# A change to a kernel

A Trainium2 kernel in Tile for eight cores. Each change is traced through the code before it is run; then its result is given, and at the end why.

## The inputs

From the reference program:

~~~python
kernel_name = 'mk_hybrid_d1_jaxref_r8_1bcb6a'
~~~

The reference program's inputs, by name, type and shape, before any split over the cores:

~~~text
L0_attn_a_hidden_states: bfloat16 [4, 512, 256]
L0_attn_a_Wq: bfloat16 [256, 256]
L0_attn_a_bq: bfloat16 [256]
L0_attn_a_Wk: bfloat16 [256, 256]
L0_attn_a_bk: bfloat16 [256]
L0_attn_a_Wv: bfloat16 [256, 256]
L0_attn_a_bv: bfloat16 [256]
L0_attn_a_Wo: bfloat16 [256, 256]
L0_attn_a_bo: bfloat16 [256]
L0_attn_a_latent_keys: bfloat16 [64, 256]
L0_attn_b_Wq: bfloat16 [256, 256]
L0_attn_b_Wk: bfloat16 [256, 256]
L0_attn_b_Wv: bfloat16 [256, 256]
L0_attn_b_Wo: bfloat16 [256, 256]
L0_attn_b_Wg1: bfloat16 [8, 256]
L0_attn_b_Wg2: bfloat16 [256, 8]
L0_attn_b_o_norm_weight: bfloat16 [8]
L0_ffn_Wsh_up: bfloat16 [2, 256, 128]
L0_ffn_Wsh_down: bfloat16 [2, 128, 256]
L0_ffn_Wrt_up: bfloat16 [16, 256, 128]
L0_ffn_Wrt_down: bfloat16 [16, 128, 256]
L0_ffn_W_router: bfloat16 [256, 16]
~~~

## The kernel

This version passes the check below.

~~~python
import math
import numpy as np
import ml_dtypes
import concourse.bass as bass
from concourse import mybir
from concourse.replica_groups import get_cc_xor_peer_info
F32 = mybir.dt.float32
BF16 = mybir.dt.bfloat16
F16 = mybir.dt.float16
ALU = mybir.AluOpType
ACTF = mybir.ActivationFunctionType
AX = mybir.AxisListType
BIG = 1e30
MASK16 = 60000.0
SAFE = 28.0
N_EXP = 16
PTW = 768
OFF_A, OFF_B = 64, 576
Q_LO = (0, 64, 128, 192)
def input_shard_spec():
    return {"L0_attn_a_hidden_states": (("core_a", "core_b"), None, None)}
def _parity_tables():
    inv = 1.0 / 10000.0 ** (np.arange(0, 8, 2, dtype=np.float32) / np.float32(8))
    fut = np.zeros((2, 128, 2, 128), np.float32)
    rot = np.zeros((2, 128, 6, 16), np.float32)
    r = np.arange(128)
    def cs(chunk):
        pos = (chunk * 32 + r % 32).astype(np.float32)
        f = pos[:, None] * inv[None, :].astype(np.float32)
        c, s = np.cos(f), np.sin(f)
        return np.concatenate([c, c, -s, s], 1)
    for p in range(2):
        for t in range(2):
            chunk = 2 * (4 * t + r // 32) + p
            rot[p, :, t] = cs(chunk) * np.float32(1.0 / math.sqrt(8))
            for n in range(16):
                b, w = n // 4, n % 4
                kc = 2 * (2 * b + w % 2) + (p if w < 2 else 1 - p)
                fut[p, n, t] = np.where(kc == chunk, BIG, np.where(kc > chunk, -BIG, 0.0))
        for b in range(4):
            w = r // 32
            rot[p, :, 2 + b] = cs(2 * (2 * b + w % 2) + np.where(w < 2, p, 1 - p))
    return fut.reshape(2, 128, 256).astype(ml_dtypes.bfloat16), rot.reshape(2, 128, 96).astype(np.float16)
def _const_tables():
    r = np.arange(128)
    ident = np.eye(128, dtype=np.float32)
    tri = np.where(np.arange(64)[None, :] >= (r % 64)[:, None], 3.0e38, 0.0)
    ind = (r[:, None] // 32 == np.arange(4)[None, :]) / 32.0
    m8 = (r[:, None] // 16 == np.arange(8)[None, :]) * 1.0
    m16 = (r[:, None] // 8 == np.arange(16)[None, :]) * 1.0
    kc = np.zeros((128, 4, 24), np.float32)
    for b in range(4):
        kc[r, b, 4 * b + r // 32] = -MASK16
        kc[:, b, 16] = 256.0
    e0 = np.zeros((128, 128), np.float32)
    e0[0] = 1.0
    rsc = np.where((r % 32 >= 8) & (r % 32 < 24), MASK16, 1.0).astype(np.float32)[:, None]
    t16 = np.concatenate([ident, ind, kc.reshape(128, 96), e0], 1).astype(np.float16)
    pick = (r[:, None] == (np.arange(256) % 16)[None, :]) * 1.0
    tb = np.concatenate([ident, tri, m8, m16, pick], 1).astype(ml_dtypes.bfloat16)
    causal = np.zeros((128, 2, 512), np.float32)
    for t in range(2):
        for q in range(128):
            i = 4 * t + q // 32
            c0 = 128 * (i // 2) + 32 * (i % 2)
            causal[q, t, c0 + q % 32 + 1:c0 + 32] = -BIG
    return t16, tb, rsc, causal.astype(ml_dtypes.bfloat16)
def kernel(tc, ins, outs):
    from contextlib import ExitStack
    nc = tc.nc
    with ExitStack() as es:
        _body(tc, nc, ins, outs[0], es)
def _body(tc, nc, ins, out, es):
    V, S, G, T = nc.vector, nc.scalar, nc.gpsimd, nc.tensor
    W = {k.replace("L0_", ""): v for k, v in ins.items()}
    cpool = es.enter_context(tc.sbuf_pool(name="const", bufs=1))
    wpool = es.enter_context(tc.sbuf_pool(name="work", bufs=2))
    spool = es.enter_context(tc.sbuf_pool(name="small", bufs=4))
    mpool = es.enter_context(tc.sbuf_pool(name="mid", bufs=4))
    psum = es.enter_context(tc.psum_pool(name="psum", bufs=6))
    pacc = es.enter_context(tc.psum_pool(name="pacc", bufs=1))
    ET = mybir.EngineType
    def ct(shape, dt=BF16, name=None):
        return cpool.tile(shape, dt, name=name)
    def ps(shape, dt=F32, name="ps"):
        return psum.tile(shape, dt, tag="ps", name=name)
    prep_n = [0]
    def ps2(shape, dt=F32, name="psp"):
        prep_n[0] ^= 1
        return pacc.tile(shape, dt, tag=f"acc{prep_n[0]}", name=name)
    xown = ct([128, 2, 256], F16, name="xown")
    xpar = ct([128, 2, 256], F16, name="xpar")
    xkv = ct([128, 2, 4, 2, 64], F16, name="xkv")
    gath = [nc.dram_tensor(f"gathered{t}", [4, 256, 256], BF16) for t in range(2)]
    gview = [g.rearrange("b (i q s) d -> b q i s d", i=4, q=2, s=32) for g in gath]
    rank = nc.sync.snap(nc.sync.partition_id())
    par = nc.sync.snap(rank % 2)
    xin = ct([128, 2, 256], name="xin")
    xsrc = W["attn_a_hidden_states"][0].rearrange("(t i q s) d -> q t i s d", t=2, i=4, q=2, s=32)
    for t in range(2):
        nc.sync.dma_start(
            out=xin[:, t, :],
            in_=xsrc[bass.ds(par, 1), t].rearrange("q i s d -> (q i) s d"),
        )
    t16_np, tb_np, rsc_np, causal_np = _const_tables()
    fut_np, rot_np = _parity_tables()
    tb_d = nc.inline_tensor(tb_np, name="const_bf16")
    t16_d = nc.inline_tensor(t16_np, name="const_f16")
    rsc_d = nc.inline_tensor(rsc_np, name="const_f32")
    fut_d = nc.inline_tensor(fut_np, name="future_tables")
    rot_d = nc.inline_tensor(rot_np, name="rope_tables")
    tb = ct([128, tb_np.shape[1]], name="tb")
    t16 = ct([128, t16_np.shape[1]], F16, name="t16")
    rsc = ct([128, 1], F32, name="rsc")
    fut = ct([128, 2, 128], name="fut")
    rot = ct([128, 96], F16, name="rot")
    lat = ct([64, 256], name="lat")
    ident, tri, m8, m16, pick = tb[:, 0:128], tb[:, 128:192], tb[:, 192:200], tb[:, 200:216], tb[:, 216:472]
    ident16, ind = t16[:, 0:128], t16[:, 128:132]
    kconst = t16[:, 132:228].rearrange("p (b c) -> p b c", b=4)
    e0 = t16[:, 228:356]
    def load2(name, eng):
        t = ct([128, 2, 256], name="w_" + name)
        eng.dma_start(out=t[:], in_=W[name].rearrange("(t p) f -> p t f", p=128))
        return t
    nc.scalar.dma_start(out=tb[:], in_=tb_d[:])
    nc.scalar.dma_start(out=lat[:], in_=W["attn_a_latent_keys"][:, :])
    wq_a = load2("attn_a_Wq", nc.scalar)
    wo_a = load2("attn_a_Wo", nc.scalar)
    nc.sync.dma_start(out=t16[:], in_=t16_d[:])
    bqv = ct([128, 2, 2], name="bqv")
    nc.sync.dma_start(out=bqv[:, 0, :], in_=W["attn_a_bq"].rearrange("(t p) -> p t", p=128))
    wv_a = load2("attn_a_Wv", nc.sync)
    nc.sync.dma_start(out=bqv[:, 1, :], in_=W["attn_a_bv"].rearrange("(t p) -> p t", p=128))
    bo = ct([1, 256], name="bo")
    nc.sync.dma_start(out=bo[:], in_=W["attn_a_bo"].rearrange("(o f) -> o f", o=1))
    wr = ct([128, 2, 16], name="wr")
    nc.sync.dma_start(out=wr[:], in_=W["ffn_W_router"].rearrange("(p k) e -> p k e", k=2))
    wup = ct([128, 18, 2, 128], name="wup")
    wdn = ct([128, 18, 256], name="wdn")
    nc.sync.dma_start(out=wup[:, 0:2], in_=W["ffn_Wsh_up"].rearrange("e (p k) d -> p e k d", k=2))
    nc.sync.dma_start(out=wdn[:, 0:2], in_=W["ffn_Wsh_down"].rearrange("e p h -> p e h"))
    wq_b = load2("attn_b_Wq", nc.sync)
    wk_b = load2("attn_b_Wk", nc.sync)
    wv_b = load2("attn_b_Wv", nc.sync)
    wo_b = load2("attn_b_Wo", nc.sync)
    wg1 = ct([8, 256], name="wg1")
    nc.sync.dma_start(out=wg1[:], in_=W["attn_b_Wg1"][:, :])
    wg2 = ct([128, 2, 8], name="wg2")
    nc.sync.dma_start(out=wg2[:], in_=W["attn_b_Wg2"].rearrange("(t p) r -> p t r", p=128))
    for q in range(2):
        sl = slice(8 * q, 8 * q + 8)
        nc.sync.dma_start(out=wup[:, 2 + 8 * q:10 + 8 * q], in_=W["ffn_Wrt_up"][sl].rearrange("e (p k) d -> p e k d", k=2))
        nc.sync.dma_start(out=wdn[:, 2 + 8 * q:10 + 8 * q], in_=W["ffn_Wrt_down"][sl].rearrange("e p h -> p e h"))
    nc.sync.dma_start(out=rsc[:], in_=rsc_d[:])
    nc.sync.dma_start(out=fut[:], in_=fut_d[bass.ds(par, 1)].rearrange("q p (t c) -> (q p) t c", t=2))
    nc.sync.dma_start(out=rot[:], in_=rot_d[bass.ds(par, 1)].rearrange("q p f -> (q p) f"))
    causal_d = nc.inline_tensor(causal_np, name="causal_table")
    causal = ct([128, 2, 512], name="causal")
    nc.sync.dma_start(out=causal[:], in_=causal_d[:])
    onorm = ct([128, 8], name="onorm")
    nc.sync.dma_start(out=onorm[:], in_=W["attn_b_o_norm_weight"][:].partition_broadcast(128))
    cc = es.enter_context(tc.collective(replica_groups=[list(range(8))], shared_outs=[xpar[:], gath[0][:], gath[1][:]], sems=3))
    es.enter_context(tc.manual_schedule(engines={ET.PE, ET.Activation, ET.DVE, ET.Pool}))
    mhalf = ct([128, 16], F32, name="mhalf")
    V.memset(mhalf[:], -0.5)
    rows = ct([128, 256], F16, name="rows")
    V.memset(rows[:], 0.0)
    gpad = ct([128, 2, 128], F16, name="gpad")
    V.memset(gpad[:], 0.0)
    Vt = ct([128, 4, 32, 9], name="Vt")
    V.memset(Vt[:, :, :, 8:9], 1.0)
    dummy = ct([128, 1], F32, name="dummy")
    Qt = ct([128, 2, 32, 32], F16, name="Qt")
    Kt = ct([128, 4, 32, 32], F16, name="Kt")
    PT = ct([128, 32, PTW], name="PT")
    G.memset(Qt[:], 0.0)
    def key_consts(bs):
        for b in bs:
            G.tensor_copy(out=Kt[:, b, :, 8:32], in_=kconst[:, b].unsqueeze(1).to_broadcast([128, 32, 24]))
    def kslice(ap, k):
        return ap.rearrange("p (c k) -> p k c", k=2)[:, k]
    def tcols(t):
        return slice(t * 128, (t + 1) * 128)
    class LN:
        def __init__(self, src, t):
            self.src, self.t = src[:, t], t
        def bn(self):
            st = spool.tile([128, 6], F32, name="st")
            self.mv = spool.tile([128, 2], F32, name="mv")
            V.bn_stats(out=st[:], in_=self.src)
            self.st = st
        def fin(self):
            V.bn_aggr(out=self.mv[:], in_=self.st[:])
            self.rs = spool.tile([128, 1], F32, name="rs")
            V.tensor_scalar(out=self.rs[:], in0=self.mv[:, 1:2], scalar1=1e-5, scalar2=None, op0=ALU.add)
            G.tensor_tensor(out=self.rs[:], in0=self.rs[:], in1=mhalf[:, 0:1], op=ALU.pow)
        def stats(self):
            self.bn()
            self.fin()
        def norm(self):
            self.xn = wpool.tile([128, 256], F16, name="xn")
            V.tensor_scalar(
                out=self.xn[:], in0=self.src, scalar1=self.mv[:, 0:1], scalar2=self.rs[:], op0=ALU.subtract, op1=ALU.mult
            )
        def transpose(self):
            self.px = ps([128, 2, 128], F16)
            for k in range(2):
                T.transpose(self.px[:, k], kslice(self.xn[:], k), ident16)
        def put(self, dst):
            self.transpose()
            V.tensor_copy(out=dst, in_=self.px[:])
        def rest(self, dst):
            self.norm()
            self.put(dst)
    S.activation(dummy[:], mhalf[:, 0:1], ACTF.Exp)
    pt = ps([128, 2, 64], BF16)
    for j in range(2):
        T.transpose(pt[:, j], lat[:, j * 128:(j + 1) * 128], ident[0:64, 0:64])
    latT = ct([128, 2, 64], name="latT")
    V.tensor_copy(out=latT[:], in_=pt[:])
    latbd = ct([128, 2, 8, 64], name="latbd")
    for j in range(2):
        (V, G)[j].tensor_tensor(
            out=latbd[:, j],
            in0=latT[:, j].unsqueeze(1).to_broadcast([128, 8, 64]),
            in1=m8.unsqueeze(2).to_broadcast([128, 8, 64]),
            op=ALU.mult,
        )
    x1 = ct([128, 2, 256], F32, name="x1")
    xnT = ct([128, 2, 256], F16, name="xnT1")
    ln = [LN(xin, t) for t in range(2)]
    ln[0].stats()
    G.memset(PT[:, :, 0:64], 0.0)
    amat = ct([128, 2, 1024], F16, name="amat")
    for j in range(2):
        for k in range(2):
            pa = ps([128, 512])
            T.matmul(pa[:], lhsT=kslice(wq_a[:, j], k), rhs=latbd[:, j], start=True, stop=True)
            S.activation(amat[:, k, j * 512:(j + 1) * 512], pa[:], ACTF.Copy, scale=0.25)
    def transpose_w(w, strided, alloc=ps2):
        pw = alloc([128, 2, 256], BF16)
        for a in range(2):
            for o in range(2):
                src = kslice(w[:, o], a) if strided else w[:, o, a * 128:(a + 1) * 128]
                T.transpose(pw[:, a, o * 128:(o + 1) * 128], src, ident)
        return pw
    pwo = transpose_w(wo_a, False)
    woTa = ct([128, 2, 256], name="woTa")
    S.copy(out=woTa[:], in_=pwo[:])
    bqb = ct([128, 2, 128], name="bqb")
    V.tensor_scalar(
        out=bqb[:], in0=bqv[:, 0, :].unsqueeze(2).to_broadcast([128, 2, 128]), scalar1=0.25, scalar2=None, op0=ALU.mult
    )
    ln[0].rest(xnT[:, :, tcols(0)])
    ln[1].stats()
    G.memset(PT[:, :, 512:576], 0.0)
    ln[1].norm()
    w01 = [ct([128, 16, 64], F16, name=f"w01_{t}") for t in range(2)]
    exs = [ct([128, 16, 64], F16, name=f"ex_{t}") for t in range(2)]
    units = [(t, hh) for t in range(2) for hh in range(2)]
    pls, v8s, d4s, rcs = {}, {}, {}, {}
    def logits(t, hh):
        pl = pls[t, hh] = ps([128, 8, 64])
        for k in range(2):
            T.matmul(pl[:], lhsT=xnT[:, k, tcols(t)], rhs=amat[:, k, hh * 512:(hh + 1) * 512], start=(k == 0), stop=False)
        T.matmul(pl[:], lhsT=bqb[:, hh], rhs=latbd[:, hh], start=False, stop=True)
    def maxes(t, hh):
        pl = pls[t, hh]
        v8 = v8s[t, hh] = ct([128, 8, 8], F32, name=f"v8_{t}{hh}")
        for h in range(8):
            V.max(out=v8[:, h], in_=pl[:, h])
        nm = d4s[t, hh, 0] = ct([128, 8], F32, name=f"nm_{t}{hh}")
        V.tensor_scalar(out=nm[:], in0=v8[:, :, 0], scalar1=-1.0, scalar2=None, op0=ALU.mult)
        d4 = d4s[t, hh] = ct([128, 8, 4], F32, name=f"d4_{t}{hh}")
        V.tensor_tensor(out=d4[:], in0=v8[:, :, 0:4], in1=v8[:, :, 0:1].to_broadcast([128, 8, 4]), op=ALU.subtract)
    def exps(t, hh):
        d4, nm = d4s[t, hh], d4s[t, hh, 0]
        S.activation(d4[:], d4[:], ACTF.Exp)
        for h in range(8):
            S.activation(exs[t][:, hh * 8 + h], pls[t, hh][:, h], ACTF.Exp, bias=nm[:, h:h + 1])
    def mask(t, hh):
        hsl = slice(hh * 8, hh * 8 + 8)
        V.tensor_tensor(
            out=w01[t][:, hsl], in0=pls[t, hh][:], in1=v8s[t, hh][:, :, 3:4].to_broadcast([128, 8, 64]), op=ALU.is_ge
        )
        s4 = spool.tile([128, 8], F32, name="s4")
        rc = spool.tile([128, 8], F16, name="rc")
        V.tensor_reduce(out=s4[:], in_=d4s[t, hh][:], axis=AX.X, op=ALU.add)
        with nc.allow_low_precision("softmax weights are kept in fp16"):
            V.reciprocal(out=rc[:], in_=s4[:])
        G.tensor_tensor(
            out=w01[t][:, hsl], in0=w01[t][:, hsl], in1=rc[:].unsqueeze(2).to_broadcast([128, 8, 64]), op=ALU.mult
        )
    def weigh(t, hh):
        hsl = slice(hh * 8, hh * 8 + 8)
        V.tensor_tensor(out=exs[t][:, hsl], in0=exs[t][:, hsl], in1=w01[t][:, hsl], op=ALU.mult)
    wTs = [ct([128, 8, 128], F16, name=f"wT{t}") for t in range(2)]
    def wtrans(t, q):
        pq = ps([128, 4, 128], F16)
        for u in range(4):
            T.transpose(pq[:, u], exs[t][:, (4 * q + u) * 2:(4 * q + u) * 2 + 2, :], ident16)
        return pq
    def wcopy(t, q, pq):
        (S.copy if q == 0 else V.tensor_copy)(out=wTs[t][:, 4 * q:4 * q + 4], in_=pq[:])
    bmat = ct([128, 8, 256], F16, name="bmat")
    cmat = ct([128, 2, 256], F16, name="cmat")
    pos = {}
    def attn_out(t, q):
        if q == 0:
            pos[t] = ps([128, 256])
            for k in range(2):
                T.matmul(pos[t][:], lhsT=xnT[:, k, tcols(t)], rhs=cmat[:, k], start=(k == 0), stop=False)
            T.matmul(pos[t][:], lhsT=e0, rhs=rows[:], start=False, stop=False)
        for kt in range(4 * q, 4 * q + 4):
            T.matmul(pos[t][:], lhsT=wTs[t][:, kt], rhs=bmat[:, kt], start=False, stop=(kt == 7))
        if q:
            V.tensor_tensor(out=x1[:, t], in0=pos[t][:], in1=xin[:, t], op=ALU.add)
    def bpart(kk):
        pb = ps2([128, 2, 256])
        for u in range(2):
            kt = 2 * kk + u
            T.matmul(
                pb[:, u], lhsT=latbd[:, kt // 4, (kt % 4) * 2:(kt % 4) * 2 + 2, :], rhs=woTa[:, kt // 4],
                start=True, stop=True,
            )
        S.copy(out=bmat[:, 2 * kk:2 * kk + 2], in_=pb[:])
    wqg = ct([128, 2, 512], name="wqg")
    wkv = ct([128, 2, 512], name="wkv")
    woTb = ct([128, 2, 256], name="woTb")
    wg2T = ct([8, 256], name="wg2T")
    def prep(w, strided, dst, alloc=ps2):
        pw = transpose_w(w, strided, alloc)
        S.copy(out=dst, in_=pw[:])
    def gate_weights():
        pg = ps([8, 256], BF16)
        for o in range(2):
            T.transpose(pg[:, o * 128:(o + 1) * 128], wg2[:, o], ident)
        S.copy(out=wg2T[:], in_=pg[:])
        pg2 = ps([128, 2, 256])
        for k in range(2):
            T.matmul(pg2[:, k], lhsT=kslice(wg1[:], k), rhs=wg2T[:], start=True, stop=True)
        S.copy(out=wqg[:, :, 256:512], in_=pg2[:])
    def warm(n):
        if n:
            pw = ps([128, 512], name="warm")
            for _ in range(n):
                T.matmul(pw[:, 0:256], lhsT=ident, rhs=wup[:, 2], start=True, stop=True)
    logits(0, 0)
    ln[1].transpose()
    bpart(0)
    bpart(1)
    logits(0, 1)
    maxes(0, 0)
    exps(0, 0)
    V.tensor_copy(out=xnT[:, :, tcols(1)], in_=ln[1].px[:])
    bpart(2)
    bpart(3)
    logits(1, 0)
    maxes(0, 1)
    exps(0, 1)
    logits(1, 1)
    pcm = ps2([128, 2, 256])
    for k in range(2):
        for j in range(2):
            T.matmul(pcm[:, k], lhsT=kslice(wv_a[:, j], k), rhs=woTa[:, j], start=(j == 0), stop=(j == 1))
    S.copy(out=cmat[:], in_=pcm[:])
    pbr = ps2([1, 256])
    for j in range(2):
        T.matmul(pbr[:], lhsT=bqv[:, 1, j:j + 1], rhs=woTa[:, j], start=(j == 0), stop=(j == 1))
    mask(0, 0)
    maxes(1, 0)
    exps(1, 0)
    mask(0, 1)
    key_consts((0, 1))
    weigh(0, 0)
    pq = wtrans(0, 0)
    wcopy(0, 0, pq)
    maxes(1, 1)
    exps(1, 1)
    S.activation(dummy[:], exs[1][:, 15, 0:1], ACTF.Gelu)
    V.tensor_tensor(out=rows[0:1], in0=pbr[:], in1=bo[:], op=ALU.add)
    weigh(0, 1)
    pq = wtrans(0, 1)
    mask(1, 0)
    wcopy(0, 1, pq)
    attn_out(0, 0)
    mask(1, 1)
    key_consts((2, 3))
    weigh(1, 0)
    attn_out(0, 1)
    pq = wtrans(1, 0)
    wcopy(1, 0, pq)
    prep(wq_b, True, wqg[:, :, 0:256])
    ln = [LN(x1, t) for t in range(2)]
    weigh(1, 1)
    pq = wtrans(1, 1)
    wcopy(1, 1, pq)
    ln[0].stats()
    prep(wk_b, True, wkv[:, :, 0:256])
    attn_out(1, 0)
    attn_out(1, 1)
    flag = ct([1, 1], mybir.dt.int32, name="flag")
    bound = {}
    def gram():
        pgr = bound["p"] = ps([128, 4, 128])
        for i in range(4):
            w = (wqg, wkv)[i // 2][:, :, 128 * (i % 2):128 * (i % 2) + 128]
            for k in range(2):
                T.matmul(pgr[:, i], lhsT=w[:, k], rhs=w[:, k], start=(k == 0), stop=(k == 1))
    def row_sums():
        mag = wpool.tile([128, 4, 128], BF16, name="mag")
        S.activation(mag[:], bound["p"][:], ACTF.Abs)
        prs = ps([128, 4, 16])
        for i in range(4):
            T.matmul(prs[:, i], lhsT=mag[:, i], rhs=m16, start=True, stop=True)
        bound["s"] = prs
    def decide():
        prs = bound["s"]
        mx = bound["m"] = spool.tile([128, 2], BF16, name="rowmax")
        V.tensor_reduce(out=mx[:], in_=prs[:].rearrange("p (w f) h -> p w (f h)", w=2), axis=AX.X, op=ALU.max)
        pt_ = ps([1, 2, 128], BF16, name="pbound")
        for i in range(2):
            T.transpose(pt_[:, i], bound["m"][:, i:i + 1], ident)
        top = spool.tile([1, 2], F32, name="top")
        V.tensor_reduce(out=top[:], in_=pt_[:], axis=AX.X, op=ALU.max)
        V.tensor_tensor(out=top[:, 0:1], in0=top[:, 0:1], in1=top[:, 1:2], op=ALU.mult)
        V.tensor_scalar(out=flag[:], in0=top[:, 0:1], scalar1=(SAFE * math.sqrt(8) / 256) ** 2, scalar2=None, op0=ALU.is_gt)
    def ffn(src, ln, emit, nw):
        xT = wpool.tile([128, 2, 256], F16, name="xT")
        gT = wpool.tile([128, 256], F16, name="gT")
        pr = ps([128, 2, 16], name="pr")
        r8 = spool.tile([128, 2, 8], F32, name="r8")
        th = spool.tile([128, 2, 16], F32, name="th")
        ln[1].bn()
        ln[0].norm()
        ln[1].fin()
        warm(nw[0])
        ln[0].put(xT[:, :, tcols(0)])
        warm(nw[3])
        for k in range(2):
            T.matmul(pr[:, 0], lhsT=xT[:, k, tcols(0)], rhs=wr[:, k], start=(k == 0), stop=(k == 1))
        warm(nw[1])
        ln[1].rest(xT[:, :, tcols(1)])
        warm(nw[2])
        for k in range(2):
            T.matmul(pr[:, 1], lhsT=xT[:, k, tcols(1)], rhs=wr[:, k], start=(k == 0), stop=(k == 1))
        mids = [None] * 9
        def up(i):
            pu = ps([128, 2, 256])
            for u in range(2):
                for k in range(2):
                    T.matmul(pu[:, u], lhsT=wup[:, 2 * i + u, k], rhs=xT[:, k], start=(k == 0), stop=(k == 1))
            mids[i] = cpool.tile([128, 2, 256], BF16, tag=f"mid_{i}", name=f"mid_{i}")
            S.activation(mids[i][:], pu[:], ACTF.Gelu)
        gates = {}
        def spread(i):
            gates[i] = mpool.tile([128, 2, 256], F16, name="gb")
            for u in range(2):
                V.stream_shuffle(out=gates[i][:, u].bitcast(F32), in_=gT[:].bitcast(F32), mask=[2 * i + u - 2] * 32)
        def weight(i, eng):
            eng.tensor_tensor(out=mids[i][:], in0=mids[i][:], in1=gates[i][:], op=ALU.mult)
        def down(i, t):
            for u in range(2):
                e = 2 * i + u
                T.matmul(acc[t][:], lhsT=mids[i][:, u, tcols(t)], rhs=wdn[:, e], start=(e == 0), stop=(e == 17))
        for t in range(2):
            V.max(out=r8[:, t], in_=pr[:, t])
        V.tensor_tensor(out=th[:], in0=pr[:], in1=r8[:, :, 0:1].to_broadcast([128, 2, 16]), op=ALU.subtract)
        S.activation(th[:], th[:], ACTF.Tanh, scale=0.5)
        top2 = spool.tile([128, 2, 16], F32, name="top2")
        re = spool.tile([128, 2, 16], F32, name="re")
        rsum = spool.tile([128, 2], F32, name="rsum")
        V.tensor_tensor(out=top2[:], in0=pr[:], in1=r8[:, :, 1:2].to_broadcast([128, 2, 16]), op=ALU.is_ge)
        V.tensor_scalar(out=re[:], in0=th[:], scalar1=-1.0, scalar2=1.0, op0=ALU.mult, op1=ALU.add)
        V.reciprocal(out=re[:], in_=re[:])
        V.scalar_tensor_tensor(out=re[:], in0=th[:], scalar=1.0, in1=re[:], op0=ALU.add, op1=ALU.mult)
        V.tensor_reduce(out=rsum[:], in_=re[:], axis=AX.X, op=ALU.add)
        V.tensor_tensor(out=top2[:], in0=top2[:], in1=re[:], op=ALU.mult)
        V.reciprocal(out=rsum[:], in_=rsum[:])
        V.tensor_tensor(
            out=gpad[:].rearrange("p t (q c) -> p t q c", q=4)[:, :, :, 0:16],
            in0=top2[:].unsqueeze(2).to_broadcast([128, 2, 4, 16]),
            in1=rsum[:].unsqueeze(2).unsqueeze(3).to_broadcast([128, 2, 4, 16]), op=ALU.mult,
        )
        acc = [pacc.tile([128, 256], F32, tag=f"acc{t}", name=f"acc{t}") for t in range(2)]
        for i in range(5):
            up(i)
        pg = ps([128, 256], F16)
        for t in range(2):
            T.transpose(pg[:, tcols(t)], gpad[:, t], ident16)
        V.tensor_copy(out=gT[:], in_=pg[:])
        for i in range(5, 9):
            up(i)
        for i in (1, 3, 5, 7):
            spread(i)
            spread(i + 1)
            weight(i, V)
            weight(i + 1, G if i < 5 else V)
        order = [(i, t) for i in range(4) for t in range(2)]
        order += [(4, 0), (5, 0), (6, 0), (4, 1), (7, 0), (8, 0)]
        order += [(i, 1) for i in range(5, 9)]
        for i, t in order:
            down(i, t)
            if (i, t) == (8, 0):
                emit(0, acc[0])
        emit(1, acc[1])
    x2 = ct([128, 2, 256], F32, name="x2")
    ln3 = []
    def emit1(t, a):
        V.tensor_tensor(out=x2[:, t], in0=a[:], in1=x1[:, t], op=ALU.add)
        ln3.append(LN(x2, t))
        ln3[t].bn()
        if t:
            ln3[0].norm()
        ln3[t].fin()
    ffn(x1, ln, emit1, nw=(2, 4, 3, 2))
    gram()
    gate_weights()
    prep(wv_b, True, wkv[:, :, 256:512], ps)
    for t in range(2):
        ln3[t].transpose()
        px = ln3[t].px
        if not t:
            ln3[1].norm()
        V.tensor_copy(out=xown[:, :, tcols(t)], in_=px[:])
        S.copy(out=xkv[:, :, 2 * t:2 * t + 2, 0], in_=px[:].rearrange("p k (b s) -> p k b s", b=2))
    row_sums()
    decide()
    prep(wo_b, False, woTb[:], ps)
    inc0 = 16
    for arm in tc.SwitchCoreId([mybir.EngineType.Pool], n=256):
        peer = get_cc_xor_peer_info(arm.logical, 1, node_id_4=arm.node_id_4)
        inc0 = bin(peer.peer_dma_mask).count("1")
        cc.remote_dma(
            xpar[:].rearrange("p k t -> p (k t)"), xown[:].rearrange("p k t -> p (k t)"),
            remote_sem=cc.sems[0], pid=peer.peer_pid, routing_id=peer.peer_routing_id, dma_engine_mask=peer.peer_dma_mask,
        )
    cc.wait_inc(cc.sems[0], inc0, acquire=[xpar[:]])
    qc = ct([128, 2, 256], F16, name="qc")
    kc = ct([128, 4, 256], F16, name="kc")
    sig = ct([128, 2, 256], F32, name="sig")
    def rope(pq, i, dst, cmp):
        raw = wpool.tile([128, 2, 32, 8], F16, name="raw")
        S.copy(out=raw[:].rearrange("p i h d -> p (i h d)"), in_=pq.rearrange("p i c -> p (i c)"))
        a = wpool.tile([128, 2, 32, 8], F16, name="ra")
        b = wpool.tile([128, 2, 32, 8], F16, name="rb")
        cs = rot[:, 16 * i:16 * i + 32].rearrange("p (i c) -> p i c", i=2)
        def tab(lo, hi):
            return cs[:, :, lo:hi].unsqueeze(2).to_broadcast([128, 2, 32, hi - lo])
        cv = cmp.rearrange("p i (h d) -> p i h d", d=8)
        V.tensor_tensor(out=a[:], in0=raw[:], in1=tab(0, 8), op=ALU.mult)
        V.tensor_tensor(out=b[:, :, :, 0:4], in0=raw[:, :, :, 4:8], in1=tab(8, 12), op=ALU.mult)
        V.tensor_tensor(out=b[:, :, :, 4:8], in0=raw[:, :, :, 0:4], in1=tab(12, 16), op=ALU.mult)
        V.tensor_tensor(out=cv, in0=a[:], in1=b[:], op=ALU.add)
        G.tensor_copy(out=dst, in_=cv)
    def project(src, w):
        pp = ps([128, 2, 256], name="pp")
        for i in range(2):
            for k in range(2):
                T.matmul(pp[:, i], lhsT=src(k, i), rhs=w(k), start=(k == 0), stop=(k == 1))
        return pp
    qTc = ct([128, 2, 256], F16, name="qTc")
    pq = project(lambda k, i: xown[:, k, tcols(i)], lambda k: wqg[:, k, 0:256])
    rope(pq[:], 0, Qt[:, :, :, 0:8], qc[:])
    pgg = project(lambda k, i: xown[:, k, tcols(i)], lambda k: wqg[:, k, 256:512])
    S.activation(sig[:], pgg[:], ACTF.Tanh, scale=0.5)
    S.activation(dummy[:], sig[:, 1, 0:1], ACTF.Exp)
    unsafe = nc.values_load(flag[0:1, 0:1], engines=(ET.PE, ET.DVE), min_val=0, max_val=1)
    V.tensor_copy(out=xkv[:, :, :, 1], in_=xpar[:].rearrange("p k (b s) -> p k b s", b=4))
    raws = []
    for b in (0, 2):
        pk = project(lambda k, i: xkv[:, k, b + i], lambda k: wkv[:, k, 0:256])
        raw = wpool.tile([128, 2, 32, 8], F16, name="rawk")
        S.copy(out=raw[:].rearrange("p i h d -> p (i h d)"), in_=pk[:].rearrange("p i c -> p (i c)"))
        raws.append(raw)
    pqc = ps([128, 2, 256], F16)
    for t in range(2):
        for f in range(2):
            T.transpose(pqc[:, f, tcols(t)], qc[:, t, 128 * f:128 * f + 128], ident16)
    S.copy(out=qTc[:], in_=pqc[:])
    def vproj(b):
        pv_ = project(lambda k, i: xkv[:, k, b + i], lambda k: wkv[:, k, 256:512])
        S.copy(out=Vt[:, b:b + 2, :, 0:8], in_=pv_[:].rearrange("p i (h d) -> p i h d", d=8))
    vproj(0)
    pkm = pacc.tile([128, 2, 16], F32, tag="acc0", name="pkm")
    kbd = ct([128, 2, 16, 16], F16, name="kbd")
    pgts = [None, None]
    def rope_k(j, f):
        hs = slice(16 * f, 16 * f + 16)
        raw = raws[j]
        a = wpool.tile([128, 2, 16, 8], F16, name="ka")
        b = wpool.tile([128, 2, 16, 8], F16, name="kb")
        cs = rot[:, 32 + 32 * j:64 + 32 * j].rearrange("p (i c) -> p i c", i=2)
        def tab(lo, hi):
            return cs[:, :, lo:hi].unsqueeze(2).to_broadcast([128, 2, 16, hi - lo])
        V.tensor_tensor(out=a[:], in0=raw[:, :, hs], in1=tab(0, 8), op=ALU.mult)
        V.tensor_tensor(out=b[:, :, :, 0:4], in0=raw[:, :, hs, 4:8], in1=tab(8, 12), op=ALU.mult)
        V.tensor_tensor(out=b[:, :, :, 4:8], in0=raw[:, :, hs, 0:4], in1=tab(12, 16), op=ALU.mult)
        cv = kc[:, 2 * j:2 * j + 2, 128 * f:128 * f + 128].rearrange("p i (h d) -> p i h d", d=8)
        V.tensor_tensor(out=cv, in0=a[:], in1=b[:], op=ALU.add)
        G.tensor_copy(out=Kt[:, 2 * j:2 * j + 2, hs, 0:8], in_=cv)
    def kmean(f):
        for b in range(4):
            T.matmul(pkm[:, f, 4 * b:4 * b + 4], lhsT=kc[:, b, 128 * f:128 * f + 128], rhs=ind, start=True, stop=True)
    def block_diag(f):
        V.tensor_tensor(
            out=kbd[:, f], in0=pkm[:, f].unsqueeze(1).to_broadcast([128, 16, 16]),
            in1=m16.unsqueeze(2).to_broadcast([128, 16, 16]), op=ALU.mult,
        )
    def gate_future(f):
        if f:
            pgts[f] = pacc.tile([128, 2, 16, 16], F32, tag="acc1", name="pgt1")
        else:
            pgts[f] = ps([128, 2, 16, 16], name="pgt")
        for t in range(2):
            T.matmul(pgts[f][:, t], lhsT=fut[:, t], rhs=pick, start=(t == 0), stop=False)
    def gate_scores(f):
        for t in range(2):
            T.matmul(pgts[f][:, t], lhsT=qTc[:, f, tcols(t)], rhs=kbd[:, f], start=False, stop=(t == 1))
    KT = ct([128, 8, 512], F16, name="KT")
    QT = ct([128, 8, 256], F16, name="QT")
    g8 = ct([128, 2, 32, 8], F32, name="g8")
    thr = ct([128, 2, 32], F32, name="thr")
    gts = ct([128, 2, 16, 16], F32, name="gts")
    def gating(gp):
        hs = slice(8 * gp, 8 * gp + 8)
        src = pgts[0] if gp < 2 else gts
        h0 = 16 * (gp // 2)
        for t in range(2):
            for h in range(8 * gp, 8 * gp + 8):
                V.max(out=g8[:, t, h], in_=src[:, t, h - h0])
        V.tensor_scalar(out=thr[:, :, hs], in0=g8[:, :, hs, 3], scalar1=-1e29, scalar2=None, op0=ALU.max)
        V.tensor_tensor(
            out=Qt[:, :, hs, 8:24], in0=src[:, :, 8 * gp - h0:8 * gp - h0 + 8],
            in1=thr[:, :, hs].unsqueeze(3).to_broadcast([128, 2, 8, 16]), op=ALU.is_lt,
        )
    def ktrans(gp, eng=None):
        pk = ps([128, 2, 512], F16, name="pk")
        for v in range(2):
            g = 2 * gp + v
            for b in range(4):
                T.transpose(pk[:, v, b * 128:(b + 1) * 128], Kt[:, b, 4 * g:4 * g + 4, :], ident16)
        (eng or (S.copy if gp < 2 else V.tensor_copy))(out=KT[:, 2 * gp:2 * gp + 2], in_=pk[:])
    def qtrans(gp):
        pq = ps([128, 2, 256], F16, name="pq")
        for v in range(2):
            g = 2 * gp + v
            for t in range(2):
                T.transpose(pq[:, v, tcols(t)], Qt[:, t, 4 * g:4 * g + 4, :], ident16)
        V.tensor_scalar(out=QT[:, 2 * gp:2 * gp + 2], in0=pq[:], scalar1=rsc[:], scalar2=None, op0=ALU.mult)
    po = [pacc.tile([128, 32, 9], F32, tag=f"acc{t}", name=f"po{t}") for t in range(2)]
    def scores(p):
        g, j = 2 * (p // 2), 2 * (p % 2)
        rr = [slice(32 * (j + u), 32 * (j + u) + 32) for u in range(2)]
        sa = {(v, u): ps([128, 448], name="sa") for v in range(2) for u in range(2)}
        sb = [ps([128, 2, 192], name="sb") for u in range(2)]
        def mm(dst, v, u, k0, q0):
            T.matmul(dst, lhsT=KT[rr[u], g + v, k0:k0 + 128], rhs=QT[rr[u], g + v, q0:256], start=True, stop=True)
        for v in range(2):
            for u in range(2):
                mm(sa[v, u][:, 192:448], v, u, 0, 0)
            for u in range(2):
                mm(sa[v, u][:, 0:192], v, u, 128, 64)
            for u in range(2):
                S.activation(PT[:, 4 * (g + v) + j + u, 64:512], sa[v, u][:], ACTF.Exp)
        for v in range(2):
            for u in range(2):
                mm(sb[u][:, v, 64:192], v, u, 256, 128)
            for u in range(2):
                mm(sb[u][:, v, 0:64], v, u, 384, 192)
        for u in range(2):
            h0 = 4 * g + j + u
            hs = slice(h0, h0 + 5, 4)
            S.activation(PT[:, hs, 576:768], sb[u][:], ACTF.Exp)
    def mins(p):
        g, j = 2 * (p // 2), 2 * (p % 2)
        for u in range(2):
            h0 = 4 * g + j + u
            hs = slice(h0, h0 + 5, 4)
            w1 = PT[0:64, hs, 64:448].rearrange("p h (a c) -> p h a c", a=2)[:, :, :, 0:64]
            w2 = PT[0:64, hs, 576:704].rearrange("p h (a c) -> p h a c", a=2)
            for w in (w1, w2):
                V.tensor_tensor(
                    out=w, in0=w, in1=tri[0:64].unsqueeze(1).unsqueeze(1).to_broadcast([64, 2, 2, 64]), op=ALU.min
                )
    def pv(p):
        g, j = 2 * (p // 2), 2 * (p % 2)
        for h in (4 * g + j, 4 * g + j + 4, 4 * g + j + 1, 4 * g + j + 5):
            for t, o, b, st, sp in (
                (0, 0, 1, True, False), (0, 256, 0, False, True),
                (1, 128, 1, True, False), (1, 384, 0, False, False), (1, 512, 3, False, False), (1, 640, 2, False, True),
            ):
                T.matmul(po[t][:, h], lhsT=PT[:, h, o:o + 128], rhs=Vt[:, b, h], start=st, stop=sp)
    fin = ct([128, 2, 256], F16, name="fin")
    finT = ct([128, 2, 256], F16, name="finT")
    def epilogue(f, tail):
        hf = slice(16 * f, 16 * f + 16)
        fs = slice(128 * f, 128 * f + 128)
        mss, sqs = [], []
        for t in range(2):
            sq = wpool.tile([128, 16, 9], F32, name="sq")
            S.activation(sq[:], po[t][:, hf], ACTF.Square)
            sqs.append(sq)
        for t in range(2):
            sq = sqs[t]
            ms = spool.tile([128, 16], F32, name="ms")
            V.tensor_reduce(out=ms[:], in_=sq[:, :, 0:8], axis=AX.X, op=ALU.add)
            V.scalar_tensor_tensor(out=ms[:], in0=sq[:, :, 8], scalar=8e-6, in1=ms[:], op0=ALU.mult, op1=ALU.add)
            if tail:
                S.activation(ms[:], ms[:], ACTF.Sqrt, scale=0.5)
            else:
                V.tensor_scalar(out=ms[:], in0=ms[:], scalar1=0.5, scalar2=None, op0=ALU.mult)
                G.tensor_tensor(out=ms[:], in0=ms[:], in1=mhalf[:], op=ALU.pow)
            mss.append(ms)
        yield
        for t in range(2):
            ms = mss[t]
            if tail:
                V.reciprocal(out=ms[:], in_=ms[:])
            on = wpool.tile([128, 16, 8], F32, name="on")
            V.tensor_tensor(out=on[:], in0=po[t][:, hf, 0:8], in1=ms[:].unsqueeze(2).to_broadcast([128, 16, 8]), op=ALU.mult)
            V.tensor_tensor(out=fin[:, t, fs], in0=on[:].rearrange("p h d -> p (h d)"), in1=sig[:, t, fs], op=ALU.mult)
        yield
        for t in range(2):
            pf = ps([128, 128], F16)
            T.transpose(pf[:], fin[:, t, fs], ident16)
            (S.copy if tail and t == 0 else V.tensor_copy)(out=finT[:, f, tcols(t)], in_=pf[:])
    gate_future(0)
    rope_k(0, 0)
    rope_k(1, 0)
    kmean(0)
    block_diag(0)
    gate_scores(0)
    vproj(2)
    rope_k(0, 1)
    ktrans(0)
    gating(0)
    rope_k(1, 1)
    ktrans(1)
    qtrans(0)
    gate_future(1)
    kmean(1)
    block_diag(1)
    V.scalar_tensor_tensor(
        out=sig[:].rearrange("p t (h d) -> p (t h) d", d=8), in0=sig[:].rearrange("p t (h d) -> p (t h) d", d=8),
        scalar=1.0, in1=onorm[:].unsqueeze(1).to_broadcast([128, 64, 8]), op0=ALU.add, op1=ALU.mult,
    )
    with tc.If(unsafe > 0):
        pg1 = ps([128, 2, 16, 16], name="pg1")
        for t in range(2):
            T.matmul(pg1[:, t], lhsT=fut[:, t], rhs=pick, start=True, stop=False)
            T.matmul(pg1[:, t], lhsT=qTc[:, 1, tcols(t)], rhs=kbd[:, 1], start=False, stop=True)
        V.tensor_copy(out=gts[:], in_=pg1[:])
        for gp in range(1, 4):
            gating(gp)
            qtrans(gp)
        for gp in range(2, 4):
            ktrans(gp, V.tensor_copy)
        rmax = ct([128, 2, 32], F32, name="rmax")
        for h in range(32):
            r = slice(32 * (h % 4), 32 * (h % 4) + 32)
            for t in range(2):
                pm = ps([128, 512], name="pm")
                T.matmul(pm[:], lhsT=ident, rhs=causal[:, t], start=True, stop=False)
                T.matmul(pm[:], lhsT=QT[r, h // 4, tcols(t)], rhs=KT[r, h // 4, :], start=False, stop=True)
                V.tensor_reduce(out=rmax[:, t, h:h + 1], in_=pm[:], axis=AX.X, op=ALU.max)
        V.tensor_scalar(out=Qt[:, :, :, 24], in0=rmax[:], scalar1=-1.0 / 256, scalar2=None, op0=ALU.mult)
        qtrans(0)
    ep = epilogue(0, False)
    for p in range(8):
        if p >= 2:
            pv(p - 2)
        if p == 5:
            next(ep)
        scores(p)
        if p == 0:
            gating(1)
        if p == 1:
            gate_scores(1)
            V.tensor_copy(out=gts[:], in_=pgts[1][:])
        if p in (2, 4):
            gating(p // 2 + 1)
        if p % 2 == 1 and p < 6:
            qtrans(p // 2 + 1)
        mins(p)
        if p in (2, 4):
            ktrans(1 + p // 2)
    S.activation(dummy[:], PT[:, 31, 767:768], ACTF.Sqrt)
    pv(6)
    next(ep)
    pv(7)
    for _ in ep:
        pass
    ep = epilogue(1, True)
    next(ep)
    S.activation(dummy[:], mhalf[:, 0:1], ACTF.Gelu)
    for _ in ep:
        pass
    x3 = ct([128, 2, 256], F32, name="x3")
    ln5 = []
    for t in range(2):
        pw = ps([128, 256])
        for f in range(2):
            T.matmul(pw[:], lhsT=finT[:, f, tcols(t)], rhs=woTb[:, f], start=(f == 0), stop=(f == 1))
        V.tensor_tensor(out=x3[:, t], in0=pw[:], in1=x2[:, t], op=ALU.add)
        ln5.append(LN(x3, t))
        if t == 0:
            ln5[t].stats()
    x4 = ct([128, 2, 256], name="x4")
    def emit2(t, a):
        V.tensor_tensor(out=x4[:, t], in0=a[:], in1=x3[:, t], op=ALU.add)
        for arm in tc.SwitchCoreId([mybir.EngineType.Pool], n=256):
            me = arm.logical % 8
            if me:
                peer = get_cc_xor_peer_info(arm.logical, me, node_id_4=arm.node_id_4)
                cc.remote_dma(
                    gview[t][me // 2, me % 2], x4[:, t],
                    remote_sem=cc.sems[1 + t], pid=peer.peer_pid, routing_id=peer.peer_routing_id,
                    dma_engine_mask=peer.peer_dma_mask,
                )
            else:
                n = 0
                for r in range(1, 8):
                    p = get_cc_xor_peer_info(arm.logical + r, r, node_id_4=arm.node_id_4)
                    n += bin(p.peer_dma_mask).count("1")
                cc.wait_inc(cc.sems[1 + t], n, acquire=[gath[t][:]])
    ffn(x3, ln5, emit2, nw=(10, 3, 2, 2))
    ov = out.rearrange("b (t i q s) d -> b q t i s d", t=2, i=4, q=2, s=32)
    with tc.If(rank < 1):
        for t in range(2):
            nc.sync.dma_start(out=ov[0, 0, t], in_=x4[:, t])
        for t in range(2):
            nc.sync.dma_start(out=out[1:4, 256 * t:256 * t + 256], in_=gath[t][1:4])
            nc.sync.dma_start(out=ov[0, 1, t], in_=gview[t][0, 1])
~~~

## The check

Each version is built for the chip and then run in the instruction-level simulator with its race detector on. The run must end, and the outputs must be finite and agree with the reference within bounds. A version can fail by a data race, a semaphore race, a deadlock, NaN or inf, wrong values, a read of memory that it has not written, or a refusal by the build. The simulator fills memory that was never written with NaN and refuses most reads of bytes that still belong to an earlier tile. Tile gives a tile its slot at its first write; tiles of one tag take their slots in the order in which the code first writes them, while other ready work may be reordered; a deadlock over slots is found when the kernel is built. The race detector takes semaphore waits and drains, with what follows from them, as order. Queue order serves between TensorE's matmuls and transposes, except in the row-tile case below; on another engine it does not order a compute instruction's write after an earlier compute instruction's read, whatever the distance. It also counts as data races, when nothing orders them, two engines on one PSUM bank and 32-partition quadrant, reads included; two matmuls from different row tiles of one tiling mode into one bank and quadrant; and two Pool instructions in which different Q7 cores both read or both write the same 16 partitions, the cores being counted from each operand's start partition. A wait on an engine's compute instruction covers its earlier compute instructions. Most reads of SBUF or PSUM bytes last written under another tensor's name are refused, padding included.

## Change 1, to the kernel above

~~~diff
--- before.py
+++ after.py
@@ -90,7 +90,6 @@
         return pacc.tile(shape, dt, tag=f"acc{prep_n[0]}", name=name)
     xown = ct([128, 2, 256], F16, name="xown")
     xpar = ct([128, 2, 256], F16, name="xpar")
-    xkv = ct([128, 2, 4, 2, 64], F16, name="xkv")
     gath = [nc.dram_tensor(f"gathered{t}", [4, 256, 256], BF16) for t in range(2)]
     gview = [g.rearrange("b (i q s) d -> b q i s d", i=4, q=2, s=32) for g in gath]
     rank = nc.sync.snap(nc.sync.partition_id())
@@ -524,10 +523,6 @@
         if not t:
             ln3[1].norm()
         V.tensor_copy(out=xown[:, :, tcols(t)], in_=px[:])
-        S.copy(out=xkv[:, :, 2 * t:2 * t + 2, 0], in_=px[:].rearrange("p k (b s) -> p k b s", b=2))
-    row_sums()
-    decide()
-    prep(wo_b, False, woTb[:], ps)
     inc0 = 16
     for arm in tc.SwitchCoreId([mybir.EngineType.Pool], n=256):
         peer = get_cc_xor_peer_info(arm.logical, 1, node_id_4=arm.node_id_4)
@@ -560,33 +555,53 @@
             for k in range(2):
                 T.matmul(pp[:, i], lhsT=src(k, i), rhs=w(k), start=(k == 0), stop=(k == 1))
         return pp
+    def half_project(pp, side, b, w):
+        x = (xown, xpar)[side]
+        for i in range(2):
+            for k in range(2):
+                T.matmul(
+                    pp[64 * side:64 * side + 64, i], lhsT=x[:, k, 64 * (b + i):64 * (b + i) + 64], rhs=w(k),
+                    start=(k == 0), stop=(k == 1),
+                )
+    def wk(k):
+        return wkv[:, k, 0:256]
+    def wv(k):
+        return wkv[:, k, 256:512]
     qTc = ct([128, 2, 256], F16, name="qTc")
     pq = project(lambda k, i: xown[:, k, tcols(i)], lambda k: wqg[:, k, 0:256])
     rope(pq[:], 0, Qt[:, :, :, 0:8], qc[:])
+    pks = [ps([128, 2, 256], name="pk0"), ps([128, 2, 256], name="pk1")]
+    for j in range(2):
+        half_project(pks[j], 0, 2 * j, wk)
     pgg = project(lambda k, i: xown[:, k, tcols(i)], lambda k: wqg[:, k, 256:512])
     S.activation(sig[:], pgg[:], ACTF.Tanh, scale=0.5)
     S.activation(dummy[:], sig[:, 1, 0:1], ACTF.Exp)
-    unsafe = nc.values_load(flag[0:1, 0:1], engines=(ET.PE, ET.DVE), min_val=0, max_val=1)
-    V.tensor_copy(out=xkv[:, :, :, 1], in_=xpar[:].rearrange("p k (b s) -> p k b s", b=4))
-    raws = []
-    for b in (0, 2):
-        pk = project(lambda k, i: xkv[:, k, b + i], lambda k: wkv[:, k, 0:256])
-        raw = wpool.tile([128, 2, 32, 8], F16, name="rawk")
-        S.copy(out=raw[:].rearrange("p i h d -> p (i h d)"), in_=pk[:].rearrange("p i c -> p (i c)"))
-        raws.append(raw)
+    row_sums()
+    decide()
+    pvs = [ps2([128, 2, 256], name="pv0"), ps2([128, 2, 256], name="pv1")]
+    for j in range(2):
+        half_project(pvs[j], 0, 2 * j, wv)
     pqc = ps([128, 2, 256], F16)
     for t in range(2):
         for f in range(2):
             T.transpose(pqc[:, f, tcols(t)], qc[:, t, 128 * f:128 * f + 128], ident16)
     S.copy(out=qTc[:], in_=pqc[:])
-    def vproj(b):
-        pv_ = project(lambda k, i: xkv[:, k, b + i], lambda k: wkv[:, k, 256:512])
-        S.copy(out=Vt[:, b:b + 2, :, 0:8], in_=pv_[:].rearrange("p i (h d) -> p i h d", d=8))
+    prep(wo_b, False, woTb[:], ps)
+    unsafe = nc.values_load(flag[0:1, 0:1], engines=(ET.PE, ET.DVE), min_val=0, max_val=1)
+    raws = []
+    for j in range(2):
+        half_project(pks[j], 1, 2 * j, wk)
+        raw = wpool.tile([128, 2, 32, 8], F16, name="rawk")
+        S.copy(out=raw[:].rearrange("p i h d -> p (i h d)"), in_=pks[j][:].rearrange("p i c -> p (i c)"))
+        raws.append(raw)
+    def vproj(j):
+        half_project(pvs[j], 1, 2 * j, wv)
+        S.copy(out=Vt[:, 2 * j:2 * j + 2, :, 0:8], in_=pvs[j][:].rearrange("p i (h d) -> p i h d", d=8))
     vproj(0)
     pkm = pacc.tile([128, 2, 16], F32, tag="acc0", name="pkm")
     kbd = ct([128, 2, 16, 16], F16, name="kbd")
     pgts = [None, None]
-    def rope_k(j, f):
+    def rope_k(j, f, copy=G.tensor_copy):
         hs = slice(16 * f, 16 * f + 16)
         raw = raws[j]
         a = wpool.tile([128, 2, 16, 8], F16, name="ka")
@@ -599,7 +614,7 @@
         V.tensor_tensor(out=b[:, :, :, 4:8], in0=raw[:, :, hs, 0:4], in1=tab(12, 16), op=ALU.mult)
         cv = kc[:, 2 * j:2 * j + 2, 128 * f:128 * f + 128].rearrange("p i (h d) -> p i h d", d=8)
         V.tensor_tensor(out=cv, in0=a[:], in1=b[:], op=ALU.add)
-        G.tensor_copy(out=Kt[:, 2 * j:2 * j + 2, hs, 0:8], in_=cv)
+        copy(out=Kt[:, 2 * j:2 * j + 2, hs, 0:8], in_=cv)
     def kmean(f):
         for b in range(4):
             T.matmul(pkm[:, f, 4 * b:4 * b + 4], lhsT=kc[:, b, 128 * f:128 * f + 128], rhs=ind, start=True, stop=True)
@@ -623,18 +638,18 @@
     g8 = ct([128, 2, 32, 8], F32, name="g8")
     thr = ct([128, 2, 32], F32, name="thr")
     gts = ct([128, 2, 16, 16], F32, name="gts")
-    def gating(gp):
-        hs = slice(8 * gp, 8 * gp + 8)
-        src = pgts[0] if gp < 2 else gts
-        h0 = 16 * (gp // 2)
-        for t in range(2):
-            for h in range(8 * gp, 8 * gp + 8):
+    def gate_mask(src, h0, lo, n):
+        hs = slice(lo, lo + n)
+        for t in range(2):
+            for h in range(lo, lo + n):
                 V.max(out=g8[:, t, h], in_=src[:, t, h - h0])
         V.tensor_scalar(out=thr[:, :, hs], in0=g8[:, :, hs, 3], scalar1=-1e29, scalar2=None, op0=ALU.max)
         V.tensor_tensor(
-            out=Qt[:, :, hs, 8:24], in0=src[:, :, 8 * gp - h0:8 * gp - h0 + 8],
-            in1=thr[:, :, hs].unsqueeze(3).to_broadcast([128, 2, 8, 16]), op=ALU.is_lt,
+            out=Qt[:, :, hs, 8:24], in0=src[:, :, lo - h0:lo - h0 + n],
+            in1=thr[:, :, hs].unsqueeze(3).to_broadcast([128, 2, n, 16]), op=ALU.is_lt,
         )
+    def gating(gp):
+        gate_mask(pgts[0] if gp < 2 else gts, 16 * (gp // 2), 8 * gp, 8)
     def ktrans(gp, eng=None):
         pk = ps([128, 2, 512], F16, name="pk")
         for v in range(2):
@@ -642,13 +657,16 @@
             for b in range(4):
                 T.transpose(pk[:, v, b * 128:(b + 1) * 128], Kt[:, b, 4 * g:4 * g + 4, :], ident16)
         (eng or (S.copy if gp < 2 else V.tensor_copy))(out=KT[:, 2 * gp:2 * gp + 2], in_=pk[:])
-    def qtrans(gp):
+    def qtrans(gp, vs=(0, 1)):
         pq = ps([128, 2, 256], F16, name="pq")
-        for v in range(2):
+        for v in vs:
             g = 2 * gp + v
             for t in range(2):
                 T.transpose(pq[:, v, tcols(t)], Qt[:, t, 4 * g:4 * g + 4, :], ident16)
-        V.tensor_scalar(out=QT[:, 2 * gp:2 * gp + 2], in0=pq[:], scalar1=rsc[:], scalar2=None, op0=ALU.mult)
+        n = len(vs)
+        V.tensor_scalar(
+            out=QT[:, 2 * gp + vs[0]:2 * gp + vs[0] + n], in0=pq[:, vs[0]:vs[0] + n], scalar1=rsc[:], scalar2=None, op0=ALU.mult
+        )
     po = [pacc.tile([128, 32, 9], F32, tag=f"acc{t}", name=f"po{t}") for t in range(2)]
     def scores(p):
         g, j = 2 * (p // 2), 2 * (p % 2)
@@ -726,36 +744,21 @@
             pf = ps([128, 128], F16)
             T.transpose(pf[:], fin[:, t, fs], ident16)
             (S.copy if tail and t == 0 else V.tensor_copy)(out=finT[:, f, tcols(t)], in_=pf[:])
-    gate_future(0)
-    rope_k(0, 0)
-    rope_k(1, 0)
-    kmean(0)
-    block_diag(0)
-    gate_scores(0)
-    vproj(2)
-    rope_k(0, 1)
-    ktrans(0)
-    gating(0)
-    rope_k(1, 1)
-    ktrans(1)
-    qtrans(0)
-    gate_future(1)
-    kmean(1)
-    block_diag(1)
-    V.scalar_tensor_tensor(
-        out=sig[:].rearrange("p t (h d) -> p (t h) d", d=8), in0=sig[:].rearrange("p t (h d) -> p (t h) d", d=8),
-        scalar=1.0, in1=onorm[:].unsqueeze(1).to_broadcast([128, 64, 8]), op0=ALU.add, op1=ALU.mult,
-    )
-    with tc.If(unsafe > 0):
-        pg1 = ps([128, 2, 16, 16], name="pg1")
-        for t in range(2):
-            T.matmul(pg1[:, t], lhsT=fut[:, t], rhs=pick, start=True, stop=False)
-            T.matmul(pg1[:, t], lhsT=qTc[:, 1, tcols(t)], rhs=kbd[:, 1], start=False, stop=True)
-        V.tensor_copy(out=gts[:], in_=pg1[:])
-        for gp in range(1, 4):
-            gating(gp)
-            qtrans(gp)
-        for gp in range(2, 4):
+    def true_maxima():
+        for j in range(2):
+            rope_k(j, 1, V.tensor_copy)
+        kmean(1)
+        block_diag(1)
+        for f in range(2):
+            pg1 = ps([128, 2, 16, 16], name="pg1")
+            for t in range(2):
+                T.matmul(pg1[:, t], lhsT=fut[:, t], rhs=pick, start=True, stop=False)
+                T.matmul(pg1[:, t], lhsT=qTc[:, f, tcols(t)], rhs=kbd[:, f], start=False, stop=True)
+            V.tensor_copy(out=gts[:], in_=pg1[:])
+            for gp in (2 * f, 2 * f + 1):
+                gate_mask(gts, 16 * f, 8 * gp, 8)
+                qtrans(gp)
+        for gp in range(4):
             ktrans(gp, V.tensor_copy)
         rmax = ct([128, 2, 32], F32, name="rmax")
         for h in range(32):
@@ -766,7 +769,29 @@
                 T.matmul(pm[:], lhsT=QT[r, h // 4, tcols(t)], rhs=KT[r, h // 4, :], start=False, stop=True)
                 V.tensor_reduce(out=rmax[:, t, h:h + 1], in_=pm[:], axis=AX.X, op=ALU.max)
         V.tensor_scalar(out=Qt[:, :, :, 24], in0=rmax[:], scalar1=-1.0 / 256, scalar2=None, op0=ALU.mult)
-        qtrans(0)
+    rope_k(0, 0)
+    rope_k(1, 0)
+    kmean(0)
+    block_diag(0)
+    with tc.If(unsafe > 0):
+        true_maxima()
+    gate_future(0)
+    gate_scores(0)
+    vproj(1)
+    ktrans(0)
+    rope_k(0, 1)
+    for v in range(2):
+        gate_mask(pgts[0], 0, 4 * v, 4)
+        qtrans(0, (v,))
+    rope_k(1, 1)
+    ktrans(1)
+    gate_future(1)
+    kmean(1)
+    block_diag(1)
+    V.scalar_tensor_tensor(
+        out=sig[:].rearrange("p t (h d) -> p (t h) d", d=8), in0=sig[:].rearrange("p t (h d) -> p (t h) d", d=8),
+        scalar=1.0, in1=onorm[:].unsqueeze(1).to_broadcast([128, 64, 8]), op0=ALU.add, op1=ALU.mult,
+    )
     ep = epilogue(0, False)
     for p in range(8):
         if p >= 2:
~~~

### Trace

1. Hunks in order.
- `xkv` tile removed, with its S and V copies.
- `row_sums()`, `decide()` and `prep(wo_b…)` move past the remote exchange.
- `half_project` writes PSUM partitions 0–63 from `xown` and 64–127 from `xpar`. `pks` holds two "ps" slots; `pvs` holds two pacc slots through `ps2`.
- `values_load` moves later; K and V projections finish from the held banks.
- `rope_k` gains a `copy` argument; `gating` is split into `gate_mask`; `qtrans` gains `vs`.
- The `If` body becomes `true_maxima()`, placed before `gate_future(0)`.
- The call order after it is rearranged.

2. Layout. The old stationary operand `xkv[:, k, b + i]` had 64 own columns, then 64 peer columns. The own copy put block `2t+b` from `(b s)` with s=64, that is `xown` columns 64(b+i) onward; the peer copy was the same with b=4. New side 0 puts `xown[:, k, 64*(b+i):…+64]` on output partitions 0–63, and side 1 puts `xpar` on 64–127. For j=1, i=1 the columns are 192:256. The rows match, so the `rot` tables, `Vt` and `ind` keep their meaning.

3. Is the half-height matmul legal and accumulated properly? K=128, M=64, N=256, output starting at partition 0 or 64. The Trainium skill's PSUM page says a `first_mm` clears the whole bank on the written quadrants only. Side 0 touches quadrants 0–1 and side 1 quadrants 2–3. Inside one side, i=0 finishes k=0,1 before i=1 starts, so no open group loses its bits. Only one row tile is used (all 128 rows), so the row-tile conflict does not arise. A [128,2,256] fp32 tile is exactly 2 KiB. All four quarters are written before the S copy reads them.

4. Which pacc tags do `pvs` get? Counting `ps2` calls: wo_a 1 (acc1), bpart 2–5 (acc0, acc1, acc0, acc1), pcm 6 (acc0), pbr 7 (acc1), wq_b 8 (acc0), wk_b 9 (acc1). The wv_b and wo_b preps pass `ps`. So pv0 is call 10, acc0, and pv1 is call 11, acc1.
`pkm` needs acc0 at `kmean(0)`: pv0's last read is the S copy of `vproj(0)`, issued earlier. `pgts[1]` needs acc1 at `gate_future(1)`: pv1's last read is in `vproj(1)`, earlier. The opposite parity would have put `kmean(0)` ahead of the matmuls that free its slot; the count excludes it. ffn's acc0/acc1 are read by `emit1` before `pvs` is written.

5. Does holding `pk0`, `pk1` and `pgr` starve the six "ps" slots? First writes from gram on: pgr, pg, pg2, pw, px0, px1, pq, pk0, pk1, pgg, prs, pt_, pqc, pw. At pgg the held ones are at most pgr, pk0, pk1, pq, px1, pgg: six, and px1 is freed by a V copy and pq by rope's S copy, neither waiting on later PE work. pgr is freed by Abs, which follows the raw copy, Tanh and Exp on ACT; all of these depend only on earlier PE work. After that pk0 and pk1 leave four slots for prs, pt_, pqc, pw.
A strict round robin would fail: pq is the seventh tile from pgr. The earlier version shows that slots come from a free pool: its `pgt` was read by `gating(1)` after the `If`, whose body takes 64 `pm` tiles.

6. The peer data. `cc.wait_inc(cc.sems[0], inc0, acquire=[xpar[:]])` precedes the first side-1 matmul in code, and Tile makes semaphores for a PE reader as it did for the V reader. `xpar` is written only by the remote DMA, and `xown` is not rewritten after the send. PE stalls on the peer at the side-1 projections, but each core's send needs the V copies into `xown`, earlier, and does not depend on those projections. No cross-core cycle.

7. Is `flag` written before `values_load`? `decide()` is now called before it, and its inputs `wqg`, `wkv[0:256]` were filled before `gram()`, which stays put. `prep(wo_b…)` still precedes any use of `woTb`.

8. The `If` body. Registers were loaded for PE and DVE only. `rope_k(j, 1, V.tensor_copy)`, `kmean`, `block_diag`, `gate_mask`, `qtrans` and `ktrans(gp, V.tensor_copy)` use PE and V alone; the new `copy` argument is what keeps Pool out.
Operands: `kbd[:, 0]` comes from `block_diag(0)` just before, `kbd[:, 1]` is made inside, `qTc` earlier. `Kt` 8:32 comes from `key_consts`, `Kt` 0:8 of heads 0–15 from the G copies and of heads 16–31 from V inside. pg1 takes `ps` slots; pv1's half-filled bank stays in acc1 undisturbed, since `kmean(1)` writes acc0.
Column 24 of `Qt` is set last, and all `qtrans` after the block transpose it again. With `unsafe` 0 it keeps G's zero.

9. After the block, new cross-engine overlaps: G rewrites `Kt` heads 16–31 that V may have written and PE read in the block, and S rewrites `KT` 0:4. These are tracked tile accesses, and Tile generates the waits for RAW, WAR and WAW; the printed code uses no manual synchronization there. How waits on a skipped body are lowered is not printed. The old body had the same kind of boundary, with PE and V accesses of `KT`, `QT` and `Qt`.

10. Split gating. `gate_mask(pgts[0], 0, 4*v, 4)`: v=0 covers heads 0–3, v=1 heads 4–7; `qtrans(0, (v,))` transposes `Qt` heads 4v..4v+3 into `pq[:, v]` and reads only `pq[:, v:v+1]`, so nothing unwritten is read. `QT[:, v:v+1]` results. `gating(1)` reads source heads 8–15; `gating(2)` and `gating(3)` read `gts` with h0=16, giving 0–15. All in range.

11. Order of the tail: `ktrans(0)`, `ktrans(1)` read heads 0–15, filled by `rope_k(*,0)`. `rope_k(*,1)` precedes `kmean(1)` and `ktrans(2)`. `rawk` has two buffers, two tiles live. V's `ka`/`kb` rotation is on one engine with tracked waits. `vproj(1)` fills `Vt` blocks 2–3 before `pv(0)`.

12. Weighing: the riskiest access is `pkm` taking acc0 while pv1 is still half done; the parity of `prep_n` (call 10 on acc0, `vproj(0)` before `kmean(0)`) closes it. Next comes the moved `If` with wider tile traffic, resting on Tile's tracking. No fault was found; the forecast is a pass.

Verdict before the run: it passes the check (chance of passing: 82 in 100).

### Result

The version passed the check.

## Why change 1 passed

A near version deadlocked:

~~~text
concourse.bass_interp.DeadlockException: Deadlock detected!
Tile pg1_1151 (needed by I-1131, BassTileConditionalBlock from kernel.py::777) is waiting for a slot of tag 'ps' of pool 'psum' (bufs=6); only 1 of that tag's slots is held (by pgt_1109), but this control-flow block can't start until as many are free as its body uses.
If the tiles on a line above must be live at the same time, raise bufs= for their tag or give some of them another tag.
Core 0, ins I-1557, InstMatmult from kernel.py::635 deadlocked waiting for instruction I-1131, BassTileConditionalBlock from kernel.py::777 to start in instruction I-1557
[cut]
~~~

From that version to this one:

~~~diff
--- before.py
+++ after.py
@@ -770,5 +770,4 @@
                 V.tensor_reduce(out=rmax[:, t, h:h + 1], in_=pm[:], axis=AX.X, op=ALU.max)
         V.tensor_scalar(out=Qt[:, :, :, 24], in0=rmax[:], scalar1=-1.0 / 256, scalar2=None, op0=ALU.mult)
-    gate_future(0)
     rope_k(0, 0)
     rope_k(1, 0)
@@ -777,4 +776,5 @@
     with tc.If(unsafe > 0):
         true_maxima()
+    gate_future(0)
     gate_scores(0)
     vproj(1)
~~~

The rule comes from the near version's message: a control-flow block cannot start until as many slots of a tag are free as its body uses, at most all of them (slots held by tiles that the body itself uses are likely excepted).

The body of `with tc.If(unsafe > 0):` uses 74 tiles of tag `ps` (2 `pg1`, 4 `pq`, 4 `pk`, 64 `pm`) over six slots, so one held slot stops it.

In the near version `gate_future(0)` stood before the block. Its matmuls first wrote `pgt_1109`, and `gate_scores(0)` and `gate_mask(pgts[0], ...)`, its later users, stood after the block. The block waited for that slot. A matmul, I-1557 (likely in `gate_scores(0)`), waited for the block.

Here `gate_future(0)` follows `true_maxima()`, so `pgt` gets its slot only afterwards. The other `ps` tiles written earlier have their last readers before the block: `pks` by the `raw` copies, `pqc` by `S.copy(out=qTc[:], ...)`, the `wo_b` tile by its `prep` copy. `pvs[1]` and `pkm` are held across it, but in `pacc`, where the body takes no new tile.

The original kernel also held `pgt` across its block, for the later `gating(1)`. Its body read `pgts[0]` itself, which is likely what protected it; the printed lines do not show the builder's counting.

On a chip. No chip run of this version is shown, and a pass in the simulator leaves that open.

The trace in hindsight. Step 4 rightly settled the `acc0`/`acc1` slots: `pv0` is call 10 and `pv1` call 11. Step 5 counted `ps` slots up to the projections, but no step counted those held when the block starts, and step 12 ranked `pkm` as the riskiest access instead. Step 5 cited the original's `pgt` held across its block only as evidence of a free pool. Step 9 rested on unprinted lowering of waits; the pass settles that doubt for the simulator's run only, and whether that run took the block is not printed.

To carry over. When a change moves a conditional block or a tile's first write around it, list the tiles of each tag the body allocates that are written before the block and still used after it; where the body needs every slot, a held one that the body does not itself use can deadlock the build.
